# A change to a kernel

A Trainium2 kernel in raw Bass. Each change is traced through the code before it is run; then its result is given, and at the end why.

## The inputs

From the reference program:

~~~python
kernel_name = 'mk_xattn_ffn_d1_seqx_r8_15c625'
~~~

The reference program's inputs, by name, type and shape:

~~~text
x: float32 [64, 128, 128]
ctx_1024: float32 [64, 120, 128]
mask_BxS2_bf0: bool [64, 120]
L0_xattn_wq: float32 [128, 128]
L0_xattn_bq: float32 [128]
L0_xattn_wk: float32 [128, 128]
L0_xattn_bk: float32 [128]
L0_xattn_wv: float32 [128, 128]
L0_xattn_bv: float32 [128]
L0_xattn_wo: float32 [128, 128]
L0_xattn_bo: float32 [128]
L0_ffn_gate_w: float32 [128, 8]
L0_ffn_bias: float32 [8]
L0_ffn_up_w: float32 [8, 128, 512]
L0_ffn_up_b: float32 [8, 512]
L0_ffn_down_w: float32 [8, 512, 128]
L0_ffn_down_b: float32 [8, 128]
L0_ffn_sw_up: float32 [128, 512]
L0_ffn_sb_up: float32 [512]
L0_ffn_sw_down: float32 [512, 128]
L0_ffn_sb_down: float32 [128]
~~~

## The kernel

This version passes the check below. Parts that the changes do not touch are left out, as marked.

~~~python
from contextlib import ExitStack
import numpy as np
import concourse.bass as bass
from concourse import mybir
F32 = mybir.dt.float32
F32R = mybir.dt.float32r
BF16 = mybir.dt.bfloat16
U8 = mybir.dt.uint8
I32 = mybir.dt.int32
ALU = mybir.AluOpType
ACT = mybir.ActivationFunctionType
AX = mybir.AxisListType
NB, LQ, LK, D = 64, 128, 120, 128
NE, FF = 8, 512
GB = 4
NG = NB // GB
T = GB * LQ
TK = GB * LK
BIG = float(2.0 ** 100)
EPS = 1e-5
# ... lines 21 to 38 stand in the diff
    c[:, C_ONES:C_ONES + 128] = (m // 8 == j).astype(np.float32).reshape(-1)
    kk, qq = np.arange(128)[:, None], np.arange(128)[None, :]
    c[:, C_TRIL:C_TRIL + 128] = (kk <= qq)
    return c
class Queues:
    def __init__(self, sem):
        self.sem, self.sems, self.count = sem, {}, {}
        self.ops = {n: [] for n in ("tensor", "vector", "scalar", "gpsimd", "sync")}
    def add(self, engine, fn, wait=(), sig=None, by=1):
        token = None
        if sig is not None:
            if sig not in self.sems:
                self.sems[sig], self.count[sig] = self.sem(sig), 0
            self.count[sig] += by
            token = (sig, self.count[sig])
        self.ops[engine].append((fn, [w for w in wait if w is not None], sig, by))
        return token
    def play(self, engine, eng):
        seen = {}
        for fn, wait, sig, by in self.ops[engine]:
            for name, value in wait:
                if seen.get(name, 0) < value:
                    eng.wait_ge(self.sems[name], value)
                    seen[name] = value
            ins = fn(eng)
            if sig is not None:
                ins.then_inc(self.sems[sig], by)
# ... lines 66 to 71 stand in the diff
        Q = Queues(lambda n: ctx.enter_context(nc.semaphore(n)))
        def pe(fn, wait=(), sig=None):
            return Q.add("tensor", fn, wait, sig)
        def dve(fn, wait=(), sig=None):
            return Q.add("vector", fn, wait, sig)
        def act(fn, wait=(), sig=None):
            return Q.add("scalar", fn, wait, sig)
        def pool(fn, wait=(), sig=None):
            return Q.add("gpsimd", fn, wait, sig)
# ... lines 81 to 87 stand in the diff
        trilb = sb("trilb", [128, 128], BF16)
        onesb = sb("onesb", [128, 128], BF16)
        vis = sb("vis", [128, 64], BF16)
        visi = sb("visi", [128, 16], I32)
        visu = visi[:, :].bitcast(U8)
        poison = sb("poison", [128, 64])
        pz = sb("pz", [128, 64])
        pt_ = sb("pt_", [128, 2])
        nhalf = sb("nhalf", [128, 4])
        uph = sb("uph", [128, EXPERTS, FF], F32R)
        upl = sb("upl", [128, EXPERTS, FF], F32R)
        dnh = sb("dnh", [128, EXPERTS, 4, 128], F32R)
# ... lines 100 to 113 stand in the diff
        gwh = sb("gwh", [128, 8], F32R)
        gwl = sb("gwl", [128, 8], F32R)
        gb = sb("gb", [8, 1])
        ngb = sb("ngb", [8, 1])
        xs_ = [sb(f"x{i}", [128, GB, 128]) for i in range(2)]
        x1_ = [sb(f"x1_{i}", [128, GB, 128]) for i in range(2)]
        xhat = sb("xhat", [128, GB, 128])
        xth = sb("xth", [128, T], F32R)
        xtl = sb("xtl", [128, T], F32R)
# ... lines 123 to 130 stand in the diff
        rstd = sb("rstd", [128, GB])
        st2 = sb("st2", [128, GB, 6])
        mv2 = sb("mv2", [128, GB, 2])
        ve2 = sb("ve2", [128, GB])
        rstd2 = sb("rstd2", [128, GB])
# ... lines 136 to 142 stand in the diff
        qblk_ = [sb(f"qblk{i}", [128, 4, 4, 128], F32R) for i in range(2)]
        NP = 5
        prob = [sb(f"prob{i}", [128, 512]) for i in range(NP)]
        vm_ = [sb(f"vm{i}", [128, 16, 32]) for i in range(2)]
        nm = sb("nm", [128, 16])
# ... lines 148 to 152 left out
        er = sb("er", [8, T])
        s1 = sb("s1", [128, 4, 8])
        s2 = sb("s2", [128, 4, 8])
        eq = sb("eq", [128, 4, 8])
        oh1 = sb("oh1", [128, 4, 8])
        oh2 = sb("oh2", [128, 4, 8])
        m1 = sb("m1", [128, 4])
        m2 = sb("m2", [128, 4])
# ... lines 161 to 171 stand in the diff
        ar = sb("ar", [128, 4])
        def f(ap):
            return ap.bitcast(F32)
        spare = [(i, None) for i in range(len(ATT))]
        def bank():
            i, last_read = spare.pop(0)
            return i, ATT[i], last_read
        def give(i, last_read):
            spare.append((i, last_read))
        t_con = dma(con[:, :], consts, sig="d_con")
        for dst, src in ((wv[:, :], wvT), (wo[:, :], woT), (gwf[:, :], gate_w), (gb[:, :], gbias),
# ... lines 183 to 195 stand in the diff
            prev = t_free_x.get(n - 2)
            dma(xs_[p][:, :, :], x[GB * n:GB * n + GB].rearrange("b q d -> q b d"), wait=[prev], sig=f"d_x{p}")
# ... lines 198 to 204 stand in the diff
        t_vis = dma(visi[0:LK, :], maskT, sig="d_vis")
        t_ub = dma(upb[:, 0, :], sb_upT, sig="d_fb")
        t_ub = dma(upb[:, 1:, :], up_bT.rearrange("p (e c) -> p e c", e=8), sig="d_fb")
        t_ub = dma(dnb[:, 0:1], sb_downT, sig="d_fb")
        t_ub = dma(dnb[:, 1:], down_bT, sig="d_fb")
        t_nh = pool(lambda e: e.memset(nhalf[:, :], -0.5), sig="p_nh")
        t_z = pool(lambda e: e.memset(f(kblk[:, :, :, :]), 0.0), sig="p_zk")
# ... lines 212 to 234 stand in the diff
        pe(lambda e, bk=bk: e.matmul(bk[:, 0:64], trilb[0:LK, :], vis[0:LK, :], start=True, stop=True),
           wait=[t, t_id, t_one])
        t = pe(lambda e, bk=bk: e.matmul(bk[:, 64:128], onesb[0:LK, :], vis[0:LK, :], start=True, stop=True,
                                         skip_group_check=True), sig="m_vis")
        dve(lambda e, bk=bk: e.tensor_reduce(pt_[:, 0:1], bk[:, 64:128], AX.X, ALU.add), wait=[t], sig="v_poi")
        t = dve(lambda e, bk=bk: e.tensor_scalar(pz[:, :], bk[:, 0:64], 0.0, 3e38, ALU.is_equal, ALU.mult), sig="v_poi")
        give(i, t)
        t = dve(lambda e: e.tensor_scalar(pt_[:, 1:2], pt_[:, 0:1], 0.0, None, ALU.is_gt), wait=[t], sig="v_poi")
        t = dve(lambda e: e.tensor_scalar(poison[:, :], pz[:, :], pt_[:, 1:2], 10.0, ALU.mult, ALU.mult),
                wait=[t], sig="v_poi")
        t_poison = dve(lambda e: e.tensor_tensor(pz[:, :], poison[:, :], poison[:, :], ALU.subtract),
                       wait=[t], sig="v_poi")
        stage_free = [None] * NP
        t_fw = {}
        k = 0
        for ex in range(EXPERTS):
            for what in range(2):
                s = prob[k % NP]
                if what == 0:
                    src = sw_up if ex == 0 else up_w[ex - 1]
                    dst = s[:, :]
                    h, l = uph[:, ex, :], upl[:, ex, :]
                else:
                    src = (sw_down if ex == 0 else down_w[ex - 1]).rearrange("(c p) h -> p c h", p=128)
                    dst = s[:, :].rearrange("p (c h) -> p c h", c=4)
                    h = dnh[:, ex, :, :].rearrange("p c h -> p (c h)")
                    l = dnl[:, ex, :, :].rearrange("p c h -> p (c h)")
                td = dma(dst, src, wait=[stage_free[k % NP]], sig=f"d_w{k % NP}")
                ta = act(lambda e, h=h, s=s: e.activation(h, s[:, :], ACT.Copy), wait=[td], sig="a_wh")
                tp = pool(lambda e, h=h, l=l, s=s: e.tensor_tensor(l, s[:, :], f(h), ALU.subtract),
                          wait=[ta, td], sig="p_wl")
                stage_free[k % NP] = tp
                t_fw[ex] = tp
# ... lines 268 to 274 stand in the diff
            for b in range(GB):
                t = dve(lambda e, b=b: e.bn_aggr(agg[:, b, :], stats[:, b, :]), wait=[t], sig=f"v_ag{tag}")
            return dve(lambda e: e.tensor_scalar(v[:, :], agg[:, :, 1], EPS, None, ALU.add),
                       wait=[t], sig=f"v_ve{tag}")
        def a_ln(n):
            xt = xs_[n % 2]
            t = ln_a(n, xt, st, mv, ve, [t_load[n], t_w], "1")
            S["rs", n] = pool(lambda e: e.tensor_tensor(rstd[:, :], ve[:, :], nhalf[:, :], ALU.pow),
                              wait=[t, t_nh, S.get(("xhat", n - 1))], sig="p_rs1")
            S["msk", n] = dve(lambda e: e.scalar_tensor_tensor(
                out=maskb[:, :, :], in0=keyb[n % 2][:, :, :].bitcast(U8), scalar=-BIG,
                in1=con[:, C_CAUS:C_CAUS + LK].unsqueeze(1).to_broadcast([128, GB, LK]),
# ... lines 287 to 297 stand in the diff
                t = dve(lambda e, b=b: e.tensor_scalar(
                    xhat[:, b, :], xt[:, b, :], mv[:, b, 0:1], rstd[:, b:b + 1], ALU.subtract, ALU.mult),
                    wait=[S["rs", n], S.get(("xt2", n - 1))], sig="v_xh")
            S["xhat", n] = t
            S["xb", n] = pool(lambda e: e.tensor_tensor(
                xt[:, :, :], xt[:, :, :], bob[:, :].unsqueeze(1).to_broadcast([128, GB, 128]), ALU.add),
                wait=[t, t_small], sig="p_xb")
        def tr4(src, wait, sig):
            i, bk, free = bank()
            for b in range(GB):
                t = pe(lambda e, b=b: e.transpose(bk[:, 128 * b:128 * b + 128], src[:, b, :], ident),
                       wait=[*wait, free], sig=sig)
            return i, bk, t
        def split(n, i, bk, t, hi, lo, wait, tag):
            th = act(lambda e: e.activation(hi[:, :], bk[:, :], ACT.Copy), wait=[t, *wait], sig=f"a_{tag}")
            tl = dve(lambda e: e.tensor_tensor(lo[:, :], bk[:, :], f(hi[:, :]), ALU.subtract),
                     wait=[th, *wait], sig=f"v_{tag}")
            give(i, tl)
            return tl
        def a_xT(n):
            S["xT", n] = i, bk, t = tr4(xhat, [S["xhat", n], t_con], "m_xT")
# ... lines 319 to 361 stand in the diff
            tm = dve(lambda e: e.tensor_reduce(nm[:, 4 * g:4 * g + 4], bk[:, 0:480].rearrange("p (j k) -> p j k", j=4),
                                               AX.X, ALU.max, negate=True),
                     wait=[t, S.get("nm_free")], sig="v_mx")
            give(i, tm)
# ... lines 366 to 372 stand in the diff
            S["nm", n, b] = dve(lambda e: e.tensor_tensor(nm2[:, :, 1], nm[:, :], f(nmh[:, :]), ALU.subtract),
                                wait=[t, S.get("nmT_read")], sig="v_nm")
            S["nm_free"] = S["nm", n, b]
        def a_nmT(n, b):
            i, bk, free = bank()
            for g in range(4):
                t = pe(lambda e, g=g: e.transpose(bk[0:8, 128 * g:128 * g + 128],
                                                  nm2[:, 4 * g:4 * g + 4, :].rearrange("p a b -> p (a b)"), ident),
                       wait=[S["nm", n, b], free], sig="m_nT")
            S["nmT_read"] = t
            S["nmT", n, b] = i, bk, t
        def a_nmTe(n, b):
            i, bk, t = S["nmT", n, b]
            te = dve(lambda e: e.tensor_copy(nmt[:, :, :], bk[0:8, :].rearrange("p (g q) -> p g q", g=4)),
                     wait=[t, S.get("nmt_free")], sig="v_nT")
            give(i, te)
            q = (GB * n + b) % 2
            for j in range(4):
                t = dma(f(qblk_[q][32 * j + 24:32 * j + 26, :, j, :]), f(nmt[2 * j:2 * j + 2, :, :]),
# ... lines 392 to 417 stand in the diff
            s = (4 * (GB * n + b) + g) % NP
            pe(lambda e: e.matmul(bk[0:LK, :], kst[:, g, LK * b:LK * b + LK],
                                  qblk_[q][:, g, :, :].rearrange("p a b -> p (a b)"), start=True, stop=False),
               wait=[S["qb", n, b], free])
            t = pe(lambda e: e.matmul(bk[0:LK, :].rearrange("p (j k) -> p j k", j=4), maskb[:, b, :],
                                      identb[:, :].unsqueeze(1).to_broadcast([128, 4, 128]), start=False, stop=True),
# ... lines 424 to 431 stand in the diff
            S["P", n, b, g] = te
        ones32 = con[:, C_ONES:C_ONES + 128].rearrange("p (j m) -> p j m", j=4)
        def a_PV(n, b):
            i, bk, free = bank()
            vm = vm_[(GB * n + b) % 2]
            for half in range(2):
                for j in range(4):
                    for g in range(4):
                        s = (4 * (GB * n + b) + g) % NP
                        w = vm[:, 4 * g + j, :] if half == 0 else ones32[:, j, :]
                        t = pe(lambda e, g=g, j=j, s=s, w=w, half=half: e.matmul(
                            bk[32 * g:32 * g + 32, 128 * half:128 * half + 128], w,
                            prob[s][:, 128 * j:128 * j + 128], start=(j == 0), stop=(j == 3), skip_group_check=True),
                            wait=[S["P", n, b, g], S["vm", n, b], free, t_zp],
# ... lines 446 to 448 left out
            S["PVd", GB * n + b] = t
            S["PV", n, b] = i, bk, t
        def a_norm(n, b):
            i, bk, t = S["PV", n, b]
            tr = dve(lambda e: e.reciprocal(rsum[:, :], bk[:, 128:256]), wait=[t, S.get("oT")], sig="v_rs")
            to = dve(lambda e: e.tensor_tensor(oT[:, :], bk[:, 0:128], rsum[:, :], ALU.mult),
                     wait=[tr, S.get("Wo")], sig="v_oT")
            give(i, to)
            S["oT"] = to
        def a_wo(n, b):
            i, bk, free = bank()
            t = pe(lambda e: e.matmul(bk[:, 0:128], oT[:, :], wo[:, :], start=True, stop=True),
                   wait=[S["oT"], t_small, free], sig="m_wo")
            S["Wo"] = t
            S["wo", n, b] = i, bk, t
        def a_x1(n, b):
            i, bk, t = S["wo", n, b]
            xt, x1 = xs_[n % 2], x1_[n % 2]
            t = dve(lambda e: e.scalar_tensor_tensor(
                out=x1[:, b, :], in0=bk[:, 0:128], scalar=pz[:, GB * n + b:GB * n + b + 1], in1=xt[:, b, :],
                op0=ALU.add, op1=ALU.add), wait=[t, S["xb", n], t_poison, S.get(("outd", n - 2))], sig="v_x1")
            give(i, t)
# ... lines 471 to 473 left out
        def a_ln2(n):
            t = ln_a(n, x1_[n % 2], st2, mv2, ve2, [S["x1", n]], "2")
            S["rs2", n] = pool(lambda e: e.tensor_tensor(rstd2[:, :], ve2[:, :], nhalf[:, :], ALU.pow),
                               wait=[t, S.get(("xh2", n - 1))], sig="p_rs2")
        def a_xn2(n):
            x1 = x1_[n % 2]
            for b in range(GB):
                t = dve(lambda e, b=b: e.tensor_scalar(
                    xhat[:, b, :], x1[:, b, :], mv2[:, b, 0:1], rstd2[:, b:b + 1], ALU.subtract, ALU.mult),
                    wait=[S["rs2", n], S["xt1", n]], sig="v_xh2")
            S["xh2", n] = t
        def a_x2T(n):
            S["x2T", n] = i, bk, t = tr4(xhat, [S["xh2", n]], "m_x2T")
            S["xt2", n] = t
        def a_x2Ts(n):
            i, bk, t = S["x2T", n]
            S["ft", n] = split(n, i, bk, t, fth_[n % 2], ftl_[n % 2],
                               [S.get(("upd", n - 2)), S.get(("rt", n - 2))], "ft")
        def a_router(n):
            i, bk, free = bank()
            h, l = fth_[n % 2], ftl_[n % 2]
            pe(lambda e: e.matmul(bk[0:8, :], gwh[:, :], h[:, :], start=True, stop=False),
               wait=[S["ft", n], t_gw, free])
# ... lines 497 to 499 left out
            S["er", n] = act(lambda e: e.activation(er[:, :], bk[0:8, :], ACT.Exp, scale=-1.0, bias=ngb[:, 0:1]),
                             wait=[t, t_gw, S.get(("erT", n - 1))], sig="a_er")
            give(i, S["er", n])
        def a_erT(n):
            i, bk, free = bank()
            for b in range(GB):
                t = pe(lambda e, b=b: e.transpose(bk[:, 8 * b:8 * b + 8], er[:, 128 * b:128 * b + 128], ident[0:8, 0:8]),
                       wait=[S["er", n], free], sig="m_eT")
            S["erT", n] = t
            t = dve(lambda e: e.tensor_scalar(s2[:, :, :], bk[:, 0:32].rearrange("p (b e) -> p b e", b=4), 1.0, None,
                                              ALU.add), wait=[t], sig="v_top")
            give(i, t)
            S["top"] = dve(lambda e: e.reciprocal(s1[:, :, :], s2[:, :, :]), wait=[t], sig="v_top")
        prio = con[:, C_PRIO:C_PRIO + 32].rearrange("p (b e) -> p b e", b=4)
        def bc(a):
            return a[:, :].unsqueeze(2).to_broadcast([128, 4, 8])
        def first(src, m, oh):
            def step(fn):
                S["top"] = dve(fn, wait=[S["top"]], sig="v_top")
            step(lambda e: e.tensor_reduce(m[:, :], src[:, :, :], AX.X, ALU.max))
            step(lambda e: e.tensor_tensor(eq[:, :, :], src[:, :, :], bc(m), ALU.is_equal))
            step(lambda e: e.tensor_tensor(eq[:, :, :], eq[:, :, :], prio, ALU.mult))
            step(lambda e: e.tensor_reduce(pm[:, :], eq[:, :, :], AX.X, ALU.max))
            step(lambda e: e.tensor_tensor(oh[:, :, :], eq[:, :, :], bc(pm), ALU.is_equal))
        def a_top1(n):
            first(s1, m1, oh1)
            S["top"] = dve(lambda e: e.scalar_tensor_tensor(
                out=s2[:, :, :], in0=oh1[:, :, :], scalar=-4.0, in1=s1[:, :, :], op0=ALU.mult, op1=ALU.add),
                wait=[S["top"]], sig="v_top")
        def a_top2(n):
# ... lines 530 to 532 left out
            step(lambda e: e.tensor_tensor(oh1[:, :, :], oh1[:, :, :], oh2[:, :, :], ALU.add))
            step(lambda e: e.tensor_tensor(s1[:, :, :], s1[:, :, :], oh1[:, :, :], ALU.mult))
            step(lambda e: e.scalar_tensor_tensor(out=m1[:, :], in0=m1[:, :], scalar=1e-6, in1=m2[:, :],
                                                  op0=ALU.add, op1=ALU.add))
            step(lambda e: e.reciprocal(m2[:, :], m1[:, :]))
            step(lambda e: e.scalar_tensor_tensor(out=wgt[:, :, :], in0=s1[:, :, :], scalar=0.1, in1=bc(m2),
                                                  op0=ALU.mult, op1=ALU.mult), wait=[S.get("wT")])
        def a_wT(n):
            i, bk, free = bank()
            S["wT"] = t = pe(lambda e: e.transpose(bk[0:32, 0:128], wgt[:, :, :].rearrange("p b e -> p (b e)"), ident),
                             wait=[S["top"], free], sig="m_wT")
            t = dve(lambda e: e.tensor_copy(wts[:, :], bk[0:32, 0:128]), wait=[t, S.get(("wd", n - 1))], sig="v_wT")
            give(i, t)
            S["wd", n] = dma(w_dram[n % 2], wts[:, :], wait=[t, S.get(("wbl", n - 2))], sig=f"d_wd{n % 2}")
        def f_wb(n, ex):
            m = (8 * n + ex - 1) % NW
            S["wb", n, ex] = dma(
                wb_[m][:, :].rearrange("p (b q) -> p b q", b=4),
                w_dram[n % 2].rearrange("(b e) q -> e b q", b=4)[ex - 1].partition_broadcast(128),
                wait=[S["wd", n], S.get(("wbf", m))], sig=f"d_wb{m}")
            S["wbl", n] = S["wb", n, ex]
# ... lines 554 to 564 stand in the diff
                S["upd", n] = S["up", k]
# ... lines 566 to 591 stand in the diff
            if cc < 3:
                return
            q = EXPERTS * n + ex
            if ex == 0:
                S["eo", q] = dve(lambda e: e.tensor_scalar(acc[:, :], bk[:, :], dnb[:, 0:1], 0.1, ALU.add, ALU.mult),
                                 wait=[t, t_ub, S.get(("accT", n - 1))], sig="v_eo")
                S["acc"] = S["eo", q]
                return
            w = (8 * n + ex - 1) % NW
            S["eo", q] = dve(lambda e: e.scalar_tensor_tensor(
                out=eo_[q % 2][:, :], in0=bk[:, :], scalar=dnb[:, ex:ex + 1], in1=wb_[w][:, :],
                op0=ALU.add, op1=ALU.mult), wait=[t, S["wb", n, ex], S.get(("ea", q - 2))], sig="v_eo")
            S["wbf", w] = S["eo", q]
            S["ea", q] = pool(lambda e: e.tensor_tensor(acc[:, :], acc[:, :], eo_[q % 2][:, :], ALU.add),
                              wait=[S["eo", q], S["acc"]], sig="p_ac")
            S["acc"] = S["ea", q]
        def f_fin(n):
            i, bk, free = bank()
            for b in range(GB):
                t = pe(lambda e, b=b: e.transpose(bk[:, 128 * b:128 * b + 128], acc[:, 128 * b:128 * b + 128], ident),
                       wait=[S["acc"], free], sig="m_fT")
# ... lines 613 to 616 left out
            t = dve(lambda e: e.tensor_scalar(am[:, :], am[:, :], 1e-6, None, ALU.add), wait=[t], sig="v_fin")
            t = dve(lambda e: e.reciprocal(ar[:, :], am[:, :]), wait=[t], sig="v_fin")
            for b in range(GB):
                tt = dve(lambda e, b=b: e.scalar_tensor_tensor(
                    out=x1[:, b, :], in0=bk[:, 128 * b:128 * b + 128], scalar=ar[:, b:b + 1], in1=x1[:, b, :],
                    op0=ALU.mult, op1=ALU.add), wait=[t], sig="v_fin")
            give(i, tt)
            S["outd", n] = dma(out[GB * n:GB * n + GB].rearrange("b q d -> q b d"), x1[:, :, :], wait=[tt],
                               sig=f"d_out{n % 2}")
        plan = {}
        def at(slot, fn, *args):
# ... lines 628 to 686 stand in the diff
            Q.play("sync", e)
# ... lines 688 to 693 stand in the diff
        @block.vector
        def _(e):
            Q.play("vector", e)
        @block.gpsimd
        def _(e):
            Q.play("gpsimd", e)
        @block.tensor
        def _(e):
            Q.play("tensor", e)
def kernel(**inputs):
    import concourse.bacc as bacc
    from concourse.bass_utils import run_bass_kernel_spmd
    def a(name):
        return np.asarray(inputs[name])
    def c(v):
        return np.ascontiguousarray(v)
    mask = c(a("mask_BxS2_bf0")).view(np.uint8)
    arrays = {
        "x": c(a("x")),
        "ctxT": c(a("ctx_1024").transpose(2, 0, 1).reshape(D, NB * LK)),
        "mask": mask.view(np.int32),
        "maskT": c(mask.T).view(np.int32),
        "wqT": c(a("L0_xattn_wq").T),
# ... lines 717 to 724 stand in the diff
        "gbias": c(a("L0_ffn_bias").reshape(8, 1)),
        "up_w": c(a("L0_ffn_up_w")),
        "up_bT": c(a("L0_ffn_up_b").reshape(8, 4, 128).transpose(2, 0, 1).reshape(128, 32)),
        "down_w": c(a("L0_ffn_down_w")),
        "down_bT": c(a("L0_ffn_down_b").T),
        "sw_up": c(a("L0_ffn_sw_up")),
        "sb_upT": c(a("L0_ffn_sb_up").reshape(4, 128).T),
        "sw_down": c(a("L0_ffn_sw_down")),
        "sb_downT": c(a("L0_ffn_sb_down").reshape(128, 1)),
# ... lines 734 to 737 left out
    for name, v in arrays.items():
        feeds[f"in_{name}"] = v
        args.append(nc.dram_tensor(f"in_{name}", v.shape, mybir.dt.from_np(v.dtype), kind="ExternalInput").ap())
    args.append(nc.dram_tensor("out_0", (NB, LQ, D), F32, kind="ExternalOutput").ap())
# ... lines 742 to 744 left out
~~~

## The check

Each version is built for the chip and then run in the instruction-level simulator with its race detector on. The run must end, and the outputs must be finite and agree with the reference within bounds. A version can fail by a data race, a semaphore race, a deadlock, NaN or inf, wrong values, a read of memory that it has not written, or a refusal by the build. The simulator fills memory that was never written with NaN and refuses most reads of bytes that still belong to an earlier tile.

## Change 1, to the kernel above

~~~diff
--- before.py
+++ after.py
@@ -21,18 +21,18 @@
 SCALE = float(1.0 / np.sqrt(8.0))
 EXPERTS = NE + 1
 CH = EXPERTS * 4
-START = 38
-C_ID, C_CAUS, C_NMQ, C_NMK, C_KONE, C_PRIO, C_ONES, C_TRIL, C_N = 0, 128, 248, 249, 250, 251, 283, 411, 539
+C_ID, C_CAUS, C_PRIO, C_ONES, C_TRIL, C_N = 0, 128, 248, 280, 408, 536
+RG = 4
+LAG = 3
+GAP = 6
+P0 = 12
+START = P0 + 3 * GAP + 18
+HI_ON_DVE = ()
 def constants():
     c = np.zeros((128, C_N), np.float32)
     c[:, C_ID:C_ID + 128] = np.eye(128)
     q, k = np.arange(128)[:, None], np.arange(LK)[None, :]
     c[:, C_CAUS:C_CAUS + LK] = np.where(k > q, -BIG, 0.0)
-    row = np.arange(128)
-    part, dd = row % 32 // 8, row % 8
-    c[:, C_NMQ] = np.where(part == 2, -1.0, 0.0)
-    c[:, C_NMK] = np.where(part == 1, -1.0, 0.0)
-    c[:, C_KONE] = np.where((part == 3) & (dd < 2), 1.0, 0.0)
     c[:, C_PRIO:C_PRIO + 32] = np.tile(8.0 - np.arange(8), 4)
     j = np.arange(4)[:, None]
     m = np.arange(32)[None, :]
@@ -66,6 +66,8 @@
 def xattn_moe_kernel(nc, x, ctxT, mask, maskT, wqT, wkT, wvT, woT, bqT, bkT, bv, bo, gate_w, gbias,
                      up_w, up_bT, down_w, down_bT, sw_up, sb_upT, sw_down, sb_downT, consts, out):
     w_dram = nc.dram_tensor("w_scratch", (2, 32, 128), F32, kind="Internal").ap()
+    q_dram = nc.dram_tensor("q_scratch", (2, 4, 32, T), F32, kind="Internal").ap()
+    k_dram = nc.dram_tensor("k_scratch", (2, 4, 32, TK), F32, kind="Internal").ap()
     with ExitStack() as ctx:
         def sb(name, shape, dt=F32):
             return ctx.enter_context(nc.sbuf_tensor(name, shape, dt))
@@ -81,7 +83,7 @@
         def dma(dst, src, wait=(), sig=None, queue="sync"):
             return Q.add(queue, lambda e: e.dma_start(dst, src), wait, sig, 16)
         banks = [ctx.enter_context(nc.psum_tensor(f"bank{i}", [128, 512], F32)) for i in range(8)]
-        UPB, DNB, ATT = banks[0:2], banks[2:4], banks[4:8]
+        UPB, DNB, ATT = banks[0:3], banks[3:4], banks[4:8]
         con = sb("con", [128, C_N])
         ident = con[:, C_ID:C_ID + 128]
         identb = sb("identb", [128, 128], BF16)
@@ -100,14 +102,13 @@
         dnl = sb("dnl", [128, EXPERTS, 4, 128], F32R)
         upb = sb("upb", [128, EXPERTS, 4])
         dnb = sb("dnb", [128, EXPERTS])
-        wqh = sb("wqh", [128, 16, 4, 8], F32R)
-        wql = sb("wql", [128, 16, 4, 8], F32R)
-        wkh = sb("wkh", [128, 16, 4, 8], F32R)
-        wkl = sb("wkl", [128, 16, 4, 8], F32R)
+        wqh = sb("wqh", [128, 128], F32R)
+        wql = sb("wql", [128, 128], F32R)
+        wkh = sb("wkh", [128, 128], F32R)
+        wkl = sb("wkl", [128, 128], F32R)
         wv = sb("wv", [128, 128])
         wo = sb("wo", [128, 128])
-        bqr = sb("bqr", [128, 4])
-        bkr = sb("bkr", [128, 4])
+        bqk = sb("bqk", [128, 2])
         bvb = sb("bvb", [128, 128])
         bob = sb("bob", [128, 128])
         gwf = sb("gwf", [128, 8])
@@ -123,8 +124,7 @@
         fth_ = [sb(f"fth{i}", [128, T], F32R) for i in range(2)]
         ftl_ = [sb(f"ftl{i}", [128, T], F32R) for i in range(2)]
         cxf = sb("cxf", [128, TK])
-        cxh = sb("cxh", [128, TK], F32R)
-        cxl = sb("cxl", [128, TK], F32R)
+        cxh, cxl = xth[:, 0:TK], xtl[:, 0:TK]
         st = sb("st", [128, GB, 6])
         mv = sb("mv", [128, GB, 2])
         ve = sb("ve", [128, GB])
@@ -136,7 +136,9 @@
         keyb = [sb(f"keyb{i}", [128, GB, LK // 4], I32) for i in range(2)]
         maskb = sb("maskb", [128, GB, LK], BF16)
         px = sb("px", [128, T])
-        pr = sb("pr", [128, T], F32R)
+        ph = sb("ph", [128, T], F32R)
+        pl = sb("pl", [128, T], F32R)
+        vv = sb("vv", [128, GB, 128])
         qst = sb("qst", [128, 4, T], F32R)
         kst = sb("kst", [128, 4, TK], F32R)
         kblk = sb("kblk", [128, 4, 4, LK], F32R)
@@ -161,11 +163,11 @@
         pm = sb("pm", [128, 4])
         wgt = sb("wgt", [128, 4, 8])
         wts = sb("wts", [32, 128])
-        NW = 3
+        NW = 2
         wb_ = [sb(f"wb{i}", [128, T]) for i in range(NW)]
         gf_ = [sb(f"gf{i}", [128, T]) for i in range(2)]
-        gh_ = [sb(f"gh{i}", [128, T], F32R) for i in range(3)]
-        gl_ = [sb(f"gl{i}", [128, T], F32R) for i in range(3)]
+        gh_ = [sb(f"gh{i}", [128, T], F32R) for i in range(RG)]
+        gl_ = [sb(f"gl{i}", [128, T], F32R) for i in range(RG)]
         eo_ = [sb(f"eo{i}", [128, T]) for i in range(2)]
         acc = sb("acc", [128, T])
         am = sb("am", [128, 4])
@@ -183,13 +185,8 @@
                          (bvb[:, :], bv.partition_broadcast(128)), (bob[:, :], bo.partition_broadcast(128)),
                          (xhat[:, 0, :], wqT), (xhat[:, 1, :], wkT)):
             t_small = dma(dst, src, sig="d_small")
-        t_bz = pool(lambda e: e.memset(bqr[:, :], 0.0), sig="p_bz")
-        t_bz = pool(lambda e: e.memset(bkr[:, :], 0.0), sig="p_bz")
-        for j in range(4):
-            for part in range(3):
-                r = 32 * j + 8 * part
-                t_bias = dma(bqr[r:r + 8, :], bqT[8 * j:8 * j + 8, :], wait=[t_bz], sig="d_bias")
-                t_bias = dma(bkr[r:r + 8, :], bkT[8 * j:8 * j + 8, :], wait=[t_bz], sig="d_bias")
+        t_bias = dma(bqk[:, 0:1], bqT, sig="d_bias")
+        t_bias = dma(bqk[:, 1:2], bkT, sig="d_bias")
         t_load = {}
         def load(n):
             p = n % 2
@@ -198,7 +195,8 @@
             t_load[n] = dma(keyb[p][:, :, :], mask[GB * n:GB * n + GB, :].partition_broadcast(128),
                             wait=[t_mask.get(n - 2)], sig=f"d_x{p}")
         def load_ctx(n):
-            t_ctx[n] = dma(cxf[:, :], ctxT[:, TK * n:TK * n + TK], wait=[t_cxl.get(n - 1)], sig="d_ctx")
+            t_ctx[n] = dma(cxf[:, :], ctxT[:, TK * n:TK * n + TK], wait=[t_cxl.get(n - 1), S.get(("cx", n - 1))], sig="d_ctx")
+        S = {}
         t_free_x, t_mask, t_ctx, t_cxl = {}, {}, {}, {}
         load(0)
         load_ctx(0)
@@ -212,23 +210,25 @@
         t_zq = None
         for qb in qblk_:
             t_zq = pool(lambda e, qb=qb: e.memset(f(qb[:, :, :, :]), 0.0), sig="p_zq")
-        for w in (wqh, wql, wkh, wkl):
-            t_zw = pool(lambda e, w=w: e.memset(f(w[:, :, :, :]), 0.0), sig="p_zw")
+        t_zs = pool(lambda e: e.memset(f(qst[:, :, :]), 0.0), sig="p_zs")
+        t_zs2 = pool(lambda e: e.memset(f(kst[:, :, :]), 0.0), sig="p_zs")
+        t_o = pool(lambda e: e.memset(f(ph[0:2, 0:TK]), 1.0), sig="p_zs")
+        for j in range(4):
+            t_tail = dma(f(kst[32 * j + 24:32 * j + 26, :, :]),
+                         f(ph[0:2, 0:TK]).unsqueeze(1).to_broadcast([2, 4, TK]), wait=[t_zs2, t_o], sig="d_tail")
+        S["pd"] = t_tail
         for v in vm_:
             t_zv = pool(lambda e, v=v: e.memset(v[:, :, :], 0.0), sig="p_zv")
         t_one = pool(lambda e: e.memset(onesb[:, :], 1.0), sig="p_one")
         for src, wh, wl in ((0, wqh, wql), (1, wkh, wkl)):
-            raw = xhat[:, src, :].rearrange("p (h o d) -> p h o d", h=16, o=1).to_broadcast([128, 16, 3, 8])
-            t = dve(lambda e, wh=wh, raw=raw: e.tensor_copy(wh[:, :, 0:3, :], raw), wait=[t_small, t_zw], sig="v_wh")
-            t_w = dve(lambda e, wh=wh, wl=wl, raw=raw: e.tensor_tensor(
-                wl[:, :, 0:3, :], raw, f(wh[:, :, 0:3, :]), ALU.subtract), wait=[t], sig="v_wl")
+            t = dve(lambda e, wh=wh, src=src: e.tensor_copy(wh[:, :], xhat[:, src, :]), wait=[t_small], sig="v_wh")
+            t_w = dve(lambda e, wh=wh, wl=wl, src=src: e.tensor_tensor(wl[:, :], xhat[:, src, :], f(wh[:, :]),
+                                                                       ALU.subtract), wait=[t], sig="v_wl")
         t = dve(lambda e: e.tensor_copy(gwh[:, :], gwf[:, :]), sig="v_gw")
         dve(lambda e: e.tensor_tensor(gwl[:, :], gwf[:, :], f(gwh[:, :]), ALU.subtract), wait=[t], sig="v_gw")
         t_gw = dve(lambda e: e.tensor_scalar(ngb[:, :], gb[:, :], -1.0, None, ALU.mult), sig="v_gw")
         dve(lambda e: e.tensor_copy(identb[:, :], ident), wait=[t_con], sig="v_id")
         t_id = dve(lambda e: e.tensor_copy(trilb[:, :], con[:, C_TRIL:C_TRIL + 128]), sig="v_id")
-        t_bk = dve(lambda e: e.tensor_scalar(bkr[:, :], bkr[:, :], con[:, C_KONE:C_KONE + 1], None, ALU.add),
-                   wait=[t_bias], sig="v_bk")
         t = dve(lambda e: e.tensor_scalar(vis[0:LK, :], visu[0:LK, :], -1.0, 1.0, ALU.mult, ALU.add),
                 wait=[t_vis], sig="v_vis")
         i, bk, free = bank()
@@ -268,7 +268,6 @@
                 k += 1
         for i in range(NP):
             t_zp = pool(lambda e, i=i: e.memset(prob[i][:, :], 0.0), wait=[stage_free[i]], sig="p_zp")
-        S = {}
         def ln_a(n, src, stats, agg, v, wait, tag):
             for b in range(GB):
                 t = dve(lambda e, b=b: e.bn_stats(stats[:, b, :], src[:, b, :]), wait=wait, sig=f"v_st{tag}")
@@ -287,11 +286,9 @@
                 op0=ALU.mult, op1=ALU.min), wait=[t_con, S.get(("Bd", n - 1, 3))], sig="v_msk")
             t_mask[n] = S["msk", n]
         def a_ctx(n):
-            t = dve(lambda e: e.tensor_copy(cxh[:, :], cxf[:, :]), wait=[t_ctx[n], S.get(("V", n - 1, 3))], sig="v_ch")
-            S["ch", n] = t
-            S["cx", n] = dve(lambda e: e.tensor_tensor(cxl[:, :], cxf[:, :], f(cxh[:, :]), ALU.subtract),
-                             wait=[t], sig="v_cl")
-            t_cxl[n] = S["cx", n]
+            t = act(lambda e: e.activation(cxh, cxf[:, :], ACT.Copy), wait=[t_ctx[n], S.get(("Qp", n - 1))],
+                    sig="a_ch")
+            S["cx", n] = dve(lambda e: e.tensor_tensor(cxl, cxf[:, :], f(cxh), ALU.subtract), wait=[t], sig="v_cl")
         def a_xhat(n):
             xt = xs_[n % 2]
             for b in range(GB):
@@ -319,43 +316,58 @@
             S["xt1", n] = t
         def a_xTs(n):
             i, bk, t = S["xT", n]
-            S["xt", n] = split(n, i, bk, t, xth, xtl, [S.get(("Qp", n - 1))], "xt")
-        def project(n, g, wh, wl, ch, cl, N, wait, bias, nmc, dst, tag):
-            i, bk, free = bank()
-            cols = lambda w: w[:, 4 * g:4 * g + 4, :, :].rearrange("p a b c -> p (a b c)")
-            pe(lambda e: e.matmul(bk[:, 0:N], cols(wh), ch[:, :], start=True, stop=False), wait=[*wait, t_w, free])
-            pe(lambda e: e.matmul(bk[:, 0:N], cols(wh), cl[:, :], start=False, stop=False))
-            t = pe(lambda e: e.matmul(bk[:, 0:N], cols(wl), ch[:, :], start=False, stop=True), sig=f"m_{tag}")
-            ta = act(lambda e: e.activation(px[:, 0:N], bk[:, 0:N], ACT.Identity, bias=bias[:, g:g + 1]),
-                     wait=[t, t_bk, t_bias, S.get("px")], sig=f"a_{tag}")
+            S["xt", n] = split(n, i, bk, t, xth, xtl, [S["Kp", n]], "xt")
+        def project(n, wh, wl, ch, cl, N, wait, col, dram, dst, free_dst, tag):
+            i, bk, free = bank()
+            pe(lambda e: e.matmul(bk[:, 0:N], wh[:, :], ch, start=True, stop=False), wait=[*wait, t_w, free])
+            pe(lambda e: e.matmul(bk[:, 0:N], wh[:, :], cl, start=False, stop=False))
+            S[tag + "p", n] = t = pe(lambda e: e.matmul(bk[:, 0:N], wl[:, :], ch, start=False, stop=True),
+                                     sig=f"m_{tag}")
+            ta = act(lambda e: e.activation(px[:, 0:N], bk[:, 0:N], ACT.Identity, bias=bqk[:, col:col + 1]),
+                     wait=[t, t_bias, S.get("px")], sig=f"a_{tag}")
             give(i, ta)
-            tr = dve(lambda e: e.tensor_copy(pr[:, 0:N], px[:, 0:N]), wait=[ta, S.get("px")], sig=f"v_{tag}r")
-            S["px"] = dve(lambda e: e.scalar_tensor_tensor(
-                out=dst[:, g, :], in0=f(pr[:, 0:N]), scalar=con[:, nmc:nmc + 1], in1=px[:, 0:N],
-                op0=ALU.mult, op1=ALU.add), wait=[tr, t_con, S.get((tag + "free", n - 1))], sig=f"v_{tag}y")
-            return t, S["px"]
-        def a_k(n, g):
-            _, S["Ks", n] = project(n, g, wkh, wkl, cxh, cxl, TK, [S["cx", n]], bkr, C_NMK, kst, "K")
-        def a_q(n, g):
-            S["Qp", n], S["Qs", n] = project(n, g, wqh, wql, xth, xtl, T, [S["xt", n]], bqr, C_NMQ, qst, "Q")
+            th = dve(lambda e: e.tensor_copy(ph[:, 0:N], px[:, 0:N]), wait=[ta, S.get("pd")], sig=f"v_{tag}h")
+            S["px"] = tl = dve(lambda e: e.tensor_tensor(pl[:, 0:N], px[:, 0:N], f(ph[:, 0:N]), ALU.subtract),
+                               wait=[th, S.get("pd")], sig=f"v_{tag}l")
+            dma(dram[0].rearrange("g r t -> (g r) t"), f(ph[:, 0:N]), wait=[th, S.get(("stk" + tag, n - 1))], sig=f"d_{tag}w")
+            td = dma(dram[1].rearrange("g r t -> (g r) t"), f(pl[:, 0:N]), wait=[tl], sig=f"d_{tag}w")
+            S["pd"] = td
+            S["w" + tag, n] = td
+        def stack(n, dram, parts, dst, free_dst, tag):
+            for j in range(4):
+                for part, hl in enumerate(parts):
+                    r = 32 * j + 8 * part
+                    t = dma(f(dst[r:r + 8, :, :]), dram[hl, :, 8 * j:8 * j + 8, :].rearrange("g d t -> d g t"),
+                            wait=[S["w" + tag, n], free_dst, t_tail], sig=f"d_{tag}s")
+            S["stk" + tag, n] = t
+        def a_k(n):
+            project(n, wkh, wkl, cxh, cxl, TK, [S["cx", n]], 1, k_dram, kst, None, "K")
+        def a_ks(n):
+            stack(n, k_dram, (0, 1, 0), kst, S.get(("Bd", n - 1, 3)), "K")
+        def a_q(n):
+            project(n, wqh, wql, xth[:, :], xtl[:, :], T, [S["xt", n]], 0, q_dram, qst, None, "Q")
+        def a_qs(n):
+            stack(n, q_dram, (0, 0, 1), qst, S.get(("qst_free", n - 1)), "Q")
         def a_kblk(n, b):
             t = None
             for j in range(4):
                 t = dma(f(kblk[32 * j:32 * j + 32, :, j, :]), f(kst[32 * j:32 * j + 32, :, LK * b:LK * b + LK]),
-                        wait=[S["Ks", n], S.get(("Ad", prev(n, b))), t_z], sig="d_kb")
+                        wait=[S["stkK", n], S.get(("Ad", prev(n, b))), t_z, t_tail], sig="d_kb")
             S["kb", n, b] = t
+            S["kbl", n] = t
         def prev(n, b, back=1):
             return GB * n + b - back
         def a_qblk(n, b):
             q = (GB * n + b) % 2
             for j in range(4):
                 t = dma(f(qblk_[q][32 * j:32 * j + 24, :, j, :]), f(qst[32 * j:32 * j + 24, :, 128 * b:128 * b + 128]),
-                        wait=[S["Qs", n], S.get(("Bdone", prev(n, b, 2))), t_zq], sig=f"d_qb{q}")
+                        wait=[S["stkQ", n], S.get(("Bdone", prev(n, b, 2))), t_zq], sig=f"d_qb{q}")
+            S["qcopied"] = t
         def a_A(n, b, g):
             i, bk, free = bank()
             pe(lambda e: e.matmul(bk[:, 0:480], qst[:, g, 128 * b:128 * b + 128],
                                   kblk[:, g, :, :].rearrange("p a b -> p (a b)"), start=True, stop=False),
-               wait=[S["kb", n, b], S["Qs", n], free])
+               wait=[S["kb", n, b], S["stkQ", n], t_zs, free])
             t = pe(lambda e: e.matmul(bk[:, 0:480].rearrange("p (j k) -> p j k", j=4), identb[:, :],
                                       maskb[:, b, :].unsqueeze(1).to_broadcast([128, 4, LK]), start=False, stop=True),
                    wait=[S["msk", n], t_id], sig="m_A")
@@ -366,7 +378,7 @@
             S["mx", n, b] = tm
             S["Ad", GB * n + b] = t
             if b == 3:
-                S["Qfree", n] = t
+                S["Aend", n] = t
         def a_nm(n, b):
             t = dve(lambda e: e.tensor_copy(nmh[:, :], nm[:, :]), wait=[S["mx", n, b]], sig="v_nm")
             dve(lambda e: e.tensor_copy(nm2[:, :, 0], f(nmh[:, :])), wait=[t, S.get("nmT_read")], sig="v_nm")
@@ -392,26 +404,28 @@
                         wait=[te, S.get(("Bdone", prev(n, b, 2))), t_zq], sig=f"d_qb{q}")
             S["qb", n, b] = t
             S["nmt_free"] = t
-        def a_V(n, b):
-            i, bk, free = bank()
-            p = (GB * n + b) % 2
-            cs = cxf_T(n, b)
-            pe(lambda e: e.matmul(bk[0:LK, 0:128], cs[0], wv[:, :], start=True, stop=False),
-               wait=[S["cx", n], t_small, free])
-            t = pe(lambda e: e.matmul(bk[0:LK, 0:128], cs[1], wv[:, :], start=False, stop=True), sig="m_V")
-            S["V", n, b] = t
-            vm = vm_[p]
-            free_v = S.get(("PVd", prev(n, b, 2)))
+        def a_V(n):
+            i, bk, free = bank()
+            for b in range(GB):
+                t = pe(lambda e, b=b: e.matmul(bk[0:LK, 128 * b:128 * b + 128], cxf[:, LK * b:LK * b + LK], wv[:, :],
+                                               start=True, stop=True, skip_group_check=True),
+                       wait=[t_ctx[n], t_small, free], sig="m_V")
+            S["Vp", n] = t
+            t_cxl[n] = t
+            te = dve(lambda e: e.tensor_tensor(
+                vv[0:LK, :, :], bk[0:LK, :].rearrange("p (b d) -> p b d", b=4),
+                bvb[0:LK, :].unsqueeze(1).to_broadcast([LK, GB, 128]), ALU.add),
+                wait=[t, t_small, S.get(("vm", n - 1, 3))], sig="v_V")
+            give(i, te)
+            S["V", n] = te
+        def a_vm(n, b):
+            vm = vm_[(GB * n + b) % 2]
             for j in range(4):
-                te = dve(lambda e, j=j: e.tensor_tensor(
+                t = pool(lambda e, j=j: e.tensor_copy(
                     vm[0:LK, :, :].rearrange("p (g j) m -> p g j m", g=4)[:, :, j, 8 * j:8 * j + 8],
-                    bk[0:LK, 0:128].rearrange("p (g j d) -> p g j d", g=4, j=4)[:, :, j, :],
-                    bvb[0:LK, :].rearrange("p (g j d) -> p g j d", g=4, j=4)[:, :, j, :], ALU.add),
-                    wait=[t, t_small, t_zv, free_v], sig="v_V")
-            give(i, te)
-            S["vm", n, b] = te
-        def cxf_T(n, b):
-            return f(cxh[:, LK * b:LK * b + LK]), f(cxl[:, LK * b:LK * b + LK])
+                    vv[0:LK, b, :].rearrange("p (g j d) -> p g j d", g=4, j=4)[:, :, j, :]),
+                    wait=[S["V", n], t_zv, S.get(("PVd", prev(n, b, 2)))], sig="p_vm")
+            S["vm", n, b] = t
         def a_B(n, b, g):
             i, bk, free = bank()
             q = (GB * n + b) % 2
@@ -424,8 +438,6 @@
                    sig="m_B")
             S["Bdone", GB * n + b] = t
             S["Bd", n, b] = t
-            if b == 3:
-                S["Kfree", n] = t
             te = act(lambda e: e.activation(prob[s][0:LK, :], bk[0:LK, :], ACT.Exp, scale=SCALE),
                      wait=[t, S.get(("pfree", s)), t_zp], sig="a_ex")
             give(i, te)
@@ -554,11 +566,11 @@
         def f_up(n, c):
             ex, cc = c // 4, c % 4
             k = CH * n + c
-            bk = UPB[k % 2]
+            bk = UPB[k % 3]
             h, l = fth_[n % 2], ftl_[n % 2]
             cols = slice(128 * cc, 128 * cc + 128)
             pe(lambda e: e.matmul(bk[:, :], uph[:, ex, cols], h[:, :], start=True, stop=False),
-               wait=[S["ft", n], t_fw[ex], S.get(("gelu", k - 2))])
+               wait=[S["ft", n], t_fw[ex], S.get(("gelu", k - 3))])
             pe(lambda e: e.matmul(bk[:, :], uph[:, ex, cols], l[:, :], start=False, stop=False))
             S["up", k] = pe(lambda e: e.matmul(bk[:, :], upl[:, ex, cols], h[:, :], start=False, stop=True), sig="m_up")
             if c == CH - 1:
@@ -566,26 +578,29 @@
         def f_gelu(n, c):
             ex, cc = c // 4, c % 4
             k = CH * n + c
-            S["gelu", k] = act(lambda e: e.activation(gf_[k % 2][:, :], UPB[k % 2][:, :], ACT.Gelu,
+            S["gelu", k] = act(lambda e: e.activation(gf_[k % 2][:, :], UPB[k % 3][:, :], ACT.Gelu,
                                                       bias=upb[:, ex, cc:cc + 1]),
                                wait=[S["up", k], t_ub, S.get(("lo", k - 2))], sig="a_ge")
         def f_hi(n, c):
             k = CH * n + c
-            S["hi", k] = act(lambda e: e.activation(gh_[k % 3][:, :], gf_[k % 2][:, :], ACT.Copy),
-                             wait=[S["gelu", k], S.get(("dn", k - 3))], sig="a_gh")
+            wait = [S["gelu", k], S.get(("dn", k - RG))]
+            if k % 6 in HI_ON_DVE:
+                S["hi", k] = dve(lambda e: e.tensor_copy(gh_[k % RG][:, :], gf_[k % 2][:, :]), wait=wait, sig="v_gh")
+            else:
+                S["hi", k] = act(lambda e: e.activation(gh_[k % RG][:, :], gf_[k % 2][:, :], ACT.Copy), wait=wait,
+                                 sig="a_gh")
         def f_lo(n, c):
             k = CH * n + c
-            S["lo", k] = dve(lambda e: e.tensor_tensor(gl_[k % 3][:, :], gf_[k % 2][:, :], f(gh_[k % 3][:, :]),
+            S["lo", k] = dve(lambda e: e.tensor_tensor(gl_[k % RG][:, :], gf_[k % 2][:, :], f(gh_[k % RG][:, :]),
                                                        ALU.subtract),
-                             wait=[S["hi", k], S.get(("dn", k - 3))], sig="v_gl")
+                             wait=[S["hi", k], S.get(("dn", k - RG))], sig="v_gl")
         def f_down(n, c):
             ex, cc = c // 4, c % 4
             k = CH * n + c
-            m = (EXPERTS * n + ex) % 2
-            bk = DNB[m]
-            h, l = gh_[k % 3], gl_[k % 3]
+            bk = DNB[0]
+            h, l = gh_[k % RG], gl_[k % RG]
             pe(lambda e: e.matmul(bk[:, :], dnh[:, ex, cc, :], h[:, :], start=(cc == 0), stop=False),
-               wait=[S["hi", k], S["lo", k], S.get(("eo", EXPERTS * n + ex - 2))])
+               wait=[S["hi", k], S["lo", k], S.get(("eo", EXPERTS * n + ex - 1))])
             pe(lambda e: e.matmul(bk[:, :], dnl[:, ex, cc, :], h[:, :], start=False, stop=False))
             S["dn", k] = t = pe(lambda e: e.matmul(bk[:, :], dnh[:, ex, cc, :], l[:, :], start=False, stop=(cc == 3)),
                                 sig="m_dn")
@@ -628,59 +643,65 @@
             plan.setdefault(slot, []).append((fn, args))
         for n in range(NG):
             o = CH * n
+            at(o + 0, a_ctx, n)
+            at(o + 0, a_V, n)
             at(o + 0, a_ln, n)
-            at(o + 0, a_ctx, n)
+            at(o + 1, a_k, n)
             at(o + 1, a_xhat, n)
+            at(o + 2, a_ks, n)
             at(o + 2, a_xT, n)
             at(o + 3, a_xTs, n)
             if n + 1 < NG:
                 at(o + 3, load_ctx, n + 1)
-            for g in range(4):
-                at(o + 2 + g, a_k, n, g)
-                at(o + 4 + g, a_q, n, g)
-            for b in range(GB):
-                at(o + 8 + 3 * b - (b > 0), a_kblk, n, b)
-                at(o + 8 + 3 * b, a_qblk, n, b) if b < 2 else at(o + 18 + 3 * (b - 2), a_qblk, n, b)
-                at(o + 9 + 3 * b, a_A, n, b, 0)
-                at(o + 9 + 3 * b, a_A, n, b, 1)
-                at(o + 10 + 3 * b, a_A, n, b, 2)
-                at(o + 10 + 3 * b, a_A, n, b, 3)
-                at(o + 11 + 3 * b, a_nm, n, b)
-                at(o + 12 + 3 * b, a_nmT, n, b)
-                at(o + 13 + 3 * b, a_nmTe, n, b)
-                at(o + 13 + 3 * b, a_V, n, b)
+            at(o + 4, a_q, n)
+            at(o + 6, a_qs, n)
+            at(o + 6, a_kblk, n, 0)
+            for b in range(GB):
+                p = o + P0 + GAP * b
+                if b:
+                    at(p - 4, a_kblk, n, b)
+                at(p, a_qblk, n, b)
+                at(p, a_A, n, b, 0)
+                at(p, a_A, n, b, 1)
+                at(p + 1, a_A, n, b, 2)
+                at(p + 1, a_A, n, b, 3)
+                at(p + 2, a_nm, n, b)
+                at(p + 3, a_nmT, n, b)
+                at(p + 4, a_nmTe, n, b)
+                at(p + 4, a_vm, n, b)
                 for g in range(4):
-                    at(o + 16 + 3 * b + g // 2, a_B, n, b, g)
-                at(o + 18 + 3 * b, a_PV, n, b)
-                at(o + 19 + 3 * b, a_norm, n, b)
-                at(o + 20 + 3 * b, a_wo, n, b)
-                at(o + 21 + 3 * b, a_x1, n, b)
+                    at(p + 7, a_B, n, b, g)
+                at(p + 9, a_PV, n, b)
+                at(p + 10, a_norm, n, b)
+                at(p + 11, a_wo, n, b)
+                at(p + 12, a_x1, n, b)
+            p = o + P0 + GAP * 3 + 13
             if n + 1 < NG:
-                at(o + 31, load, n + 1)
-            at(o + 31, a_ln2, n)
-            at(o + 32, a_xn2, n)
-            at(o + 33, a_x2T, n)
-            at(o + 34, a_x2Ts, n)
-            at(o + 35, a_router, n)
-            at(o + 36, a_erT, n)
-            at(o + 37, a_top1, n)
-            at(o + 38, a_top2, n)
-            at(o + 39, a_wT, n)
+                at(o + 30, load, n + 1)
+            at(p, a_ln2, n)
+            at(p + 1, a_xn2, n)
+            at(p + 2, a_x2T, n)
+            at(p + 3, a_x2Ts, n)
+            at(p + 4, a_router, n)
+            at(p + 5, a_erT, n)
+            at(p + 6, a_top1, n)
+            at(p + 7, a_top2, n)
+            at(p + 8, a_wT, n)
             for ex in range(1, EXPERTS):
-                at(o + START + 4 * ex - 2, f_wb, n, ex)
-            at(o + START + CH + 4, f_fin, n)
-        for slot in range(START + CH * NG + 5):
+                at(o + START + 4 * ex - 1, f_wb, n, ex)
+            at(o + START + CH + LAG + 2, f_fin, n)
+        for slot in range(START + CH * NG + LAG + 3):
             def ffn(fn, lag):
                 k = slot - START - lag
                 if 0 <= k < CH * NG:
                     fn(k // CH, k % CH)
+            ffn(f_hi, 1)
             ffn(f_up, 0)
-            ffn(f_hi, 1)
             for fn, args in plan.get(slot, []):
                 fn(*args)
             ffn(f_gelu, 0)
             ffn(f_lo, 1)
-            ffn(f_down, 2)
+            ffn(f_down, LAG)
         block = ctx.enter_context(nc.Block())
         @block.sync
         def _(e):
@@ -688,6 +709,8 @@
             for p in range(2):
                 e.wait_ge(Q.sems[f"d_out{p}"], Q.count[f"d_out{p}"])
                 e.wait_ge(Q.sems[f"d_wd{p}"], Q.count[f"d_wd{p}"])
+            for name in ("d_Qw", "d_Kw"):
+                e.wait_ge(Q.sems[name], Q.count[name])
         @block.scalar
         def _(e):
             Q.play("scalar", e)
@@ -717,8 +740,8 @@
         "wkT": c(a("L0_xattn_wk").T),
         "wvT": c(a("L0_xattn_wv").T),
         "woT": c(a("L0_xattn_wo").T),
-        "bqT": c(a("L0_xattn_bq").reshape(4, 4, 8).transpose(1, 2, 0).reshape(32, 4)),
-        "bkT": c(a("L0_xattn_bk").reshape(4, 4, 8).transpose(1, 2, 0).reshape(32, 4)),
+        "bqT": c(a("L0_xattn_bq").reshape(128, 1)),
+        "bkT": c(a("L0_xattn_bk").reshape(128, 1)),
         "bv": c(a("L0_xattn_bv")),
         "bo": c(a("L0_xattn_bo")),
         "gate_w": c(a("L0_ffn_gate_w")),
~~~

### Trace

1. Hunks in order.
 - Constants: `START = P0 + 3 * GAP + 18` = 48; `con` shrinks to 536 columns.
 - `q_dram` and `k_dram` are added; the up path gets three PSUM banks and the down path one.
 - `wqh`..`wkl` become [128,128] and `bqk` replaces `bqr`/`bkr`; `cxh`/`cxl` become views of `xth`/`xtl`.
 - `ph`, `pl`, `vv` are added, `NW` falls to 2, `gh`/`gl` grow to 4.
 - Tail rows of `kst` are filled on `d_tail`; `qst`/`kst` are zeroed on `p_zs`.
 - `a_ctx` uses ScalarE; `project` and `stack` go through DRAM on `d_Qw`, `d_Kw`, `d_Qs`, `d_Ks`.
 - `a_V` covers a whole group; `a_vm` is on GpSimd.
 - FFN ring indices change, the slot plan is rewritten, and the sync tail waits on `d_Qw`/`d_Kw`.

2. Space. Per partition, the weights lose 6144 bytes, `cxh`/`cxl` 3840 and `wb` 2048. `ph`/`pl` for `pr` adds 2048, `vv` 2048 and the `gh`/`gl` buffers 4096. The net is a decrease.

3. Do the stacked rows hold what the old projection made? Column 32g+8j+d of `wqT` is head 4g+j, element d, which matches `dram[hl, :, 8 * j:8 * j + 8, :]`. Q parts `(0, 0, 1)` and K parts `(0, 1, 0)` match the old -1 masks at parts 2 and 1. Rows 24 and 25 of each `kst` block become 1.0, as `C_KONE` gave. The values agree.

4. Is the DRAM round trip ordered? `dram[0]` waits `("stk" + tag, n - 1)`; `dram[1]` is next on sync, so it inherits that wait. `td` is the full count of 32 per group on `d_Qw`, so both copies must land before `stack` passes. The Trainium skill says that intermediate DMA counts prove nothing; only full totals are used here. `ph` and `pl` are rewritten only after `S.get("pd")`, first `t_tail`, then each `td`. Closed.

5. `("qst_free", n - 1)` is set in no printed line. Can `stack` overwrite `qst` early? The `a_qs(n)` copies wait for `wQ`, hence for Q matmuls at o+4. B(n-1,3), at o+1 on TensorE, waited for the full `d_qb` count, which includes the `qblk` copies. The A reads precede the DVE `v_mx`, which precedes the split that feeds Q. The order is transitive, so the missing key does no harm.

6. `cxh` aliasing `xth`: `a_ctx` waits for `("Qp", n - 1)`, and `a_xTs` waits for `S["Kp", n]`. `cxf` reload waits for `t_cxl` (the V matmuls) and `cx`. `load_ctx` at o+3 follows both names being set at o+0. Closed.

7. `xhat` is now interleaved: `a_xhat(n)` at o+1, `a_xT(n)` at o+2, `a_xn2(n-1)` at o+8. The last waits only for `xt1` of n-1. DVE has, however, passed `tl` of the split at o+3, which waits for `th`, which waits for the transposes of group n. The reverse direction is covered by `a_x2Ts(n-1)` at o+10. Closed by DVE's completed waits.

8. FFN rings. `f_hi` of chunk k at slot k+1 waits for `("dn", k - RG)`, set at slot k-1. `f_up` waits for `gelu` k-3, `f_down` for `eo` of the previous expert. `f_wb` at START+4ex-1 finds `wbf` from expert ex-2, set at START+4ex-2. `a_wT` at o+51 stands ahead of the first `f_wb` at o+51. These keys exist when read.

9. `kblk`: `a_kblk(n,b)` at p-4 needs A of the previous b, emitted at p-6 and p-5. `a_vm` at p+4 needs `PVd` two back, at p-3. `vv` for n at o waits for `vm` of (n-1,3), at o-2. These close.

10. Now `maskb`, one buffer, written in `a_ln(n)` with
 `wait=[t_con, S.get(("Bd", n - 1, 3))]`.
 The readers are the second matmuls of `a_A` and `a_B`. Is `("Bd", n - 1, 3)` set before `a_ln(n)` runs? The plan has `p = o + P0 + GAP * b` and `at(p + 7, a_B, n, b, g)`. For b=3, p = o+30 and B is at o+37. `CH` is 36, so `a_ln(n+1)` is at o+36. For n=0, `a_ln(1)` is traced at slot 36 and B(0,3,0..3) at slot 37. `S.get` returns None, and `Queues.add` drops None. In the old plan B of b=3 was at o+25 and o+26, before o+36, so the wait was real.

11. Does anything else order the two accesses? The mask write on DVE follows `bn_stats`/`bn_aggr` of group 1, which wait for `t_load[1]` (issued at slot 30). Other DVE predecessors are `a_V(1)`'s add and `a_x1(0,2)` at slot 36, whose PE producers all precede B(0,3). None waits for B. So the write can come before B's read of `maskb[:, 3, :]`.
 In the other direction, B waits for `S["qb", 0, 3]`, whose DMAs follow `nmTe` at slot 34, and for `free`. Banks handed out to B in slot 37 were last given at or before `a_V(1)`'s `give(i, te)`, which precedes the mask write on DVE. Nothing later is waited for. The accesses are unordered both ways.

12. A middle trip, n=3: `a_ln(4)` at slot 144, B(3,3) at slot 145. The key for B(3,3) is again absent. The last pair is `a_ln(15)` at 540 and B(14,3) at 541. Every group boundary has it. If DVE wins, B also takes the next group's mask, so values would suffer too where the two masks differ.

13. Remaining keys: `load(n+1)` at o+30 uses the release of group n-1 (its x1 at o+6); `a_ks(n)` at o+2 uses `Bd` from o+1, which exists. The same key is thus good for `kst` and too early for `maskb`.

14. Forecast: the `maskb` write by VectorE for group n+1 and the TensorE reads in B(n,3) have no order, because the protecting token is looked up one slot before it exists. This is present on every schedule and would be reported by the race detector from the first boundary, ahead of any value comparison.

Verdict before the run: it fails with a data race (chance of passing: 4 in 100).

### Result

The version failed with a data race.

~~~text
RaceCondition: Single-core race (core 0)
READ(maskb) without proper synchronization with prior op WRITE(maskb) which is DVE instruction #89, but this READ is only synchronized with DVE instructions through #76.
Prior Instruction I-6753 : DVE TensorScalarPtr out=[dt.bfloat16@maskb_set:[[480, 128], [1, 480]]] in=[dt.uint8@keyb1_set:[[480, 128], [1, 480]], -1267650600228229400000000000000, dt.float32@con_set+128:[[536, 128], [0, 4], [1, 120]]] op0=AluOpType.mult reverse0=False op1=AluOpType.min reverse1=False apply_transpose=False is_tensor_scalar_addr=False is_scalar_tensor_tensor=True is_tensor_tensor_scan=False negate_second_output=False  update:S[v_msk]++1
Current Instruction I-13109 :  PE Matmult out=[dt.float32@bank4_set:[[512, 120], [1, 512]]] in=[dt.bfloat16@identb_set:[[128, 128], [0, 4], [1, 128]], dt.bfloat16@maskb_set+360:[[480, 128], [1, 120]]] start_tensor_calc=False stop_tensor_calc=True tile_size=(128, 128) tile_position=(0, 0)  update:S[m_B]++1
~~~

## Trying a fix

Steps 10 to 12 found this: PE I-13109 reads `maskb_set+360`, batch 3's slice, unordered with DVE #89 (I-6753), whose input `keyb1_set` marks group 1. The mask write must be traced after `a_B`, so that its existing lookup yields a token; a second buffer is unnecessary.

~~~diff
--- before.py
+++ after.py
@@ -281,4 +281,5 @@
             S["rs", n] = pool(lambda e: e.tensor_tensor(rstd[:, :], ve[:, :], nhalf[:, :], ALU.pow),
                               wait=[t, t_nh, S.get(("xhat", n - 1))], sig="p_rs1")
+        def a_msk(n):
             S["msk", n] = dve(lambda e: e.scalar_tensor_tensor(
                 out=maskb[:, :, :], in0=keyb[n % 2][:, :, :].bitcast(U8), scalar=-BIG,
@@ -650,4 +651,5 @@
             at(o + 1, a_xhat, n)
             at(o + 2, a_ks, n)
+            at(o + 2, a_msk, n)
             at(o + 2, a_xT, n)
             at(o + 3, a_xTs, n)
~~~

`a_msk(n)` at o+2 finds `("Bd", n - 1, 3)` from o+1 and still precedes `a_A` at o+12. Its new wait points only to earlier-traced work, so no cycle arises, and no space or bank is added. `keyb` stays covered by the `t_load` wait in `a_ln`. The early `("xt2", n - 1)` lookup in `a_xhat` is harmless, since VectorE has passed the splits. A later fault hidden by this early race remains the main risk. Chance of passing: 85 in 100.

The patched version passed the check.

The run confirms that the later trace point removes the race and that the check finds no other fault behind it; the patched version was not run on a chip. The patch cures the fault and keeps the single buffer, so the mask write cannot begin before the matmuls of B(n-1,3) end. "marks group 1" overreads: `keyb1` marks an odd group. "must be traced after `a_B`" is too strong: with a second `maskb`, and the lookup changed to group n-2, the write could stay at o+0.

## Why change 1 failed

The rule comes from the message and from the Trainium skill's architecture page: engines run in parallel and synchronize only through semaphores. Before the change, the `Bd` token in the mask write's wait list protected the single buffer. It covers the mask-reading matmuls of all four `a_B` calls, because the skill says that TensorE matmuls complete in program order. A chip could be harmed, since B can take the next group's mask (not run).

The trace in hindsight. The forecast was right, by the right cause. Steps 10 and 11 decided it and hold.

Step 8 is false in part: "finds `wbf` from expert ex-2" fails for ex=1 and 2. There the earlier users are experts 7 and 8 of group n-1, whose `eo` is set at o+46 and o+50, before the reads at o+51 and o+55. The ring stays safe.

Step 11's list of the other VectorE predecessors leaves out the `cxl` subtraction of `a_ctx(1)` at slot 36. That subtraction waits for the ScalarE copy, whose waits are for `t_ctx[1]` and `Qp` of group 0, and so not for B(0,3); the conclusion stands.

Step 7's "waits only for `xt1`" leaves out the `rs2` wait of `a_xn2`; its conclusion stands. Step 9's slots for `kblk` and `PVd` hold only inside a group. For b=0, `a_kblk` is at o+6 and the previous A at o-6 and o-5; for b=0 and 1, the `PVd` two back is set at o-3 and o+3, before `a_vm` at o+16 and o+22. The keys still exist when read.

Step 13's "its x1 at o+6" rests on left-out lines, as the assignment of `t_free_x` is not printed. The pass of the patched version fits the closures in steps 4 to 9.

To carry over. When a schedule is retimed and waits are looked up by name with a `get` that may return nothing, recompute for each lookup whether the slot that sets the key comes before the slot that reads it (within one slot, the order of the calls decides), at group boundaries above all. A missing key is a fault only where no other chain of waits orders the two accesses, as step 5 shows for `qst_free`.
